# A change to a kernel

A Trainium2 kernel in raw Bass. Each change is traced through the code before it is run; then its result is given, and at the end why.

## The inputs

From the reference program:

~~~python
kernel_name = 'mk_gps_d1_gnn_r8_58dd70'
~~~

The reference program's inputs, by name, type and shape:

~~~text
x: float32 [1250, 1024]
src: int32 [40000]
dst: int32 [40000]
edge_weight: float32 [40000]
L0_gnn_W: float32 [1024, 1024]
L0_gnn_b: float32 [1024]
L0_mix_W_qkv: float32 [1024, 3072]
L0_mix_b_qkv: float32 [3072]
L0_mix_W_proj: float32 [1024, 1024]
L0_mix_b_proj: float32 [1024]
L0_ffn_router_weight: float32 [8, 1024]
L0_ffn_ff_pre_act_weight: float32 [8, 512, 1024]
L0_ffn_gate_weight: float32 [8, 512, 1024]
L0_ffn_ff_post_act_weight: float32 [8, 1024, 512]
~~~

## The kernel

This version passes the check below. Parts that the changes do not touch are left out, as marked.

~~~python
from contextlib import ExitStack, contextmanager
import concourse.bass as bass
from concourse import mybir
F32 = mybir.dt.float32
FR = mybir.dt.float32r
BF16 = mybir.dt.bfloat16
I32 = mybir.dt.int32
ALU = mybir.AluOpType
ACT = mybir.ActivationFunctionType
X = mybir.AxisListType.X
T = 1250
TT = 125
NT = T // TT
D = 1024
HC = D // 128
SC = 512
NG = 8
HG = 2
PAIRS = 4
KVW = 129
AW = 130
QCUT = [0, 418, 834, 1250]
UNITS = 2 * NT + 3 * PAIRS
NE = 40000
EC = NE // TT
BC = 8
EB = BC * TT
NBLK = EC // BC
BPG = NBLK // HG
NB = NT * NT
CHUNK = 128
NCH = -(-((NE + NB * (CHUNK - 1)) // CHUNK) // 4) * 4
BW = 129
MAGIC = 1.5 * 2.0**23
NX = 8
DFF = 512
FC = DFF // 128
CAP = 391
CAPR = CAP + 1
CA = CAPR // 4
EPS = 1.1920929e-07
LNEPS = 1e-05
class Count:
    def __init__(self, engine, sem):
        self.engine, self.sem, self.n = engine, sem, 0
    def then(self, instruction):
        instruction.then_inc(self.sem, 1)
        self.n = self.n + 1
        self.engine.wait_ge(self.sem, self.n)
    @contextmanager
    def loop(self, it, times, per):
        start = self.n
        self.n = start + it * per
        self.used = 0
        before = self.n
        inner = Body(self, before, per)
        yield inner
        assert inner.k == per, f"the body raises its semaphore {inner.k} times"
        self.n = start + times * per
class Body:
    def __init__(self, count, base, per):
        self.count, self.base, self.k = count, base, 0
    def then(self, instruction):
        instruction.then_inc(self.count.sem, 1)
        self.k += 1
        self.count.engine.wait_ge(self.count.sem, self.base + self.k)
def build(nc, x, edges_n, edges_c, w_c, wmain, bqkv, bg, wr_t, wpre, wgate, wpost, out, debug=None):
    with ExitStack() as ctx:
        names = [0]
        def at(off, shape, dt, name):
            t = nc.alloc_sbuf_tensor_at(name, shape, dt, offset=BASE + off)
            size = 4 if dt != BF16 else 2
            for n in shape[1:]:
                size *= n
            assert BASE + off + size <= nc.sbuf_usable_end, (name, BASE + off + size - nc.sbuf_usable_end)
            return t
        def sem(name):
            return ctx.enter_context(nc.semaphore(name))
        def dram(name, shape, dt=F32):
            return nc.dram_tensor(name, shape, dt).ap()
        BASE = -(-nc.sbuf_base // 32) * 32
        A = 0
        SL = A + 81920
        RAW = SL + 32768
        WR = RAW + 16384
        RR = WR + NB * BW * 4 + 16
        RR = -(-RR // 32) * 32
        xt_hi = at(A, [128, HC, T], FR, "xt_hi")
        xt_lo = at(A + 40000, [128, HC, T], FR, "xt_lo")
        s0_hi = at(SL, [128, 8, SC], FR, "s0_hi")
        s0_lo = at(SL + 16384, [128, 8, SC], FR, "s0_lo")
# ... lines 92 to 116 left out
        adj = at(WR, [TT, NB * BW], F32, "adj")
# ... lines 118 to 123 left out
        def take(nbytes):
            nonlocal o
            r = o
            o += -(-nbytes // 32) * 32
            return r
# ... lines 129 to 131 left out
        iota = at(take(500), [128, TT], F32, "iota")
# ... lines 133 to 135 left out
        offs = at(take(NCH * 4), [1, NCH], I32, "offs")
        stats = at(take(48), [TT, 2, 6], F32, "stats")
        mv = at(take(8), [TT, 2], F32, "mv")
        rstd = at(take(8), [TT, 2], F32, "rstd")
# ... lines 140 to 145 left out
        carry = at(take(4), [NB, 1], F32, "carry")
        zt = at(take(32), [TT, 2, 2, 2], F32, "zt")
        pw = at(take(4), [1, 1], F32, "pw")
        CST = o
        br = at(take(4000), [NB, 2, EB], BF16, "br")
        oht = at(take(2000), [NB, EB], BF16, "oht")
        sm = at(take(4000), [NB, EB], F32, "sm")
        RECO = o
        rec = at(take(EC * 16), [TT, EC, 4], F32, "rec")
        pk = at(take(64), [TT, 2, BC], F32, "pk")
        idx = at(take(64), [TT, 2, BC], I32, "idx")
        rs = at(take(256), [TT, 2, BC, 4], F32, "rs")
        t_b = at(take(4096), [128, 2, SC], F32, "t_b")
        e_b = at(take(4096), [128, 2, SC], F32, "e_b")
        rl = at(CST, [128, NCH, 4], F32, "rl")
        ohs = at(RECO, [128, 2, 128], F32, "ohs")
        ohd = at(RECO + 1024, [128, 2, 128], F32, "ohd")
        mvt = at(RECO + 2048, [128, 2, 128], F32, "mvt")
        y_hi = at(A, [TT, NT, D], FR, "y_hi")
        y_lo = at(A + 40960, [TT, NT, D], FR, "y_lo")
        yraw = at(RAW, [TT, 4, D], F32, "yraw")
        w_hi = at(CST, [TT, NT, TT], FR, "w_hi")
        w_lo = at(CST + 5024, [TT, NT, TT], FR, "w_lo")
        bgb = at(SL, [TT, D], F32, "bgb")
        xt2 = at(SL + 4096, [TT, 2, D], F32, "xt2")
        at2 = at(SL + 12288, [TT, 2, D], F32, "at2")
        gt2 = at(SL + 20480, [TT, 2, D], F32, "gt2")
# ... lines 173 to 176 left out
        MW = TT * NT * (NT + 1) // 2
# ... lines 178 to 199 left out
        P = ctx.enter_context(nc.psum_tensor("P", [128, 8, 512], F32))
        bkt_d = dram("bkt_d", [NE], BF16)
        hist_d = dram("hist_d", [NB])
        rec_d = dram("rec_d", [128 * NCH, 4])
# ... lines 204 to 213 left out
        act_step = sem("act_step")
# ... lines 215 to 231 left out
        w_used = sem("w_used")
        bias_in = sem("bias_in")
        bias_free = sem("bias_free")
        proj = sem("proj")
# ... lines 236 to 245 left out
        br_in = [sem(f"br_in{i}") for i in range(2)]
        br_free = sem("br_free")
        sm_ok = sem("sm_ok")
        rs_ok = sem("rs_ok")
        scat = [sem(f"scat{i}") for i in range(2)]
        ein_zero = sem("ein_zero")
        g_evac = sem("g_evac")
        y_st = [sem(f"y_st{i}") for i in range(2)]
        rl_in = sem("rl_in")
        oh_ok = sem("oh_ok")
        mv_ok = sem("mv_ok")
        oh_free = sem("oh_free")
        acc_free = sem("acc_free")
        ch_mm = sem("ch_mm")
        nrm_ok = sem("nrm_ok")
        nrm_sq = sem("nrm_sq")
        nsc_ok = sem("nsc_ok")
        y_in = [sem(f"y_in{i}") for i in range(4)]
        yh_ok = sem("yh_ok")
        yl_ok = sem("yl_ok")
        wh_ok = sem("wh_ok")
        wl_ok = sem("wl_ok")
# ... lines 268 to 311 left out
        MOE = 8 * NG
# ... lines 313 to 326 left out
        def _(sp):
            def load_group(g, first=False):
                for p in range(4):
                    if not first:
                        sp.wait_ge(lo_ok, g * 8 + 2 * p - 6)
                    sp.dma_start(raw[:, 2 * p:2 * p + 2, :], wm_v[:, g, 2 * p:2 * p + 2, :]).then_inc(raw_in[p], 16)
# ... lines 333 to 342 left out
                for j in range(PAIRS):
                    sp.wait_ge(at_evac, cg * 20 + 5 * j + 6)
                    sp.dma_start(attn_v[:, :, cg * PAIRS + j, :], sa[:, j % 2, :, :]).then_inc(sa_st[j % 2], 16)
            load_group(7)
            for g in range(2):
                with sp.Fori(0, NT // 2) as it:
                    for c in range(2):
                        sp.wait_ge(g_evac, it * 2 + (g * NT + c + 1))
                        sp.dma_start(y_v[:, it * 2 + c, g, :], t_b[0:TT, c, :]).then_inc(y_st[c], 16)
            for c in range(2):
                sp.wait_ge(scat[c], 16 + 16 * BC * NBLK // 2)
            sp.wait_ge(rs_ok, NBLK)
            sp.dma_start(rl[:, :, :], rec_d.rearrange("(p k) f -> p k f", p=128)).then_inc(rl_in, 16)
            sp.wait_ge(g_evac, 2 * NT)
            sp.dma_start(bgb[:, :], bg.partition_broadcast(TT)).then_inc(bg_in, 16)
            for c in range(2):
                sp.wait_ge(y_st[c], 16 * NT)
                sp.wait_ge(sa_st[c], 64)
            for j in range(NT):
                if j >= 4:
                    sp.wait_ge(yl_ok, j - 3)
                sp.dma_start(yraw[:, j % 4, :], yt_v[:, j, :]).then_inc(y_in[j % 4], 16)
# ... lines 365 to 386 left out
            def load_moe(e, k, src):
                for p in range(4):
                    sp.wait_ge(lo_ok, e * 24 + (MOE + 8 * k + 2 * p - 6))
                    sp.dma_start(raw[:, 2 * p:2 * p + 2, :], src[:, 2 * p:2 * p + 2, :]).then_inc(raw_in[p], 16)
# ... lines 391 to 421 left out
        def _(act):
# ... lines 423 to 427 left out
            def split_hi(g, dst, first=False, src=None):
                for s in range(8):
                    act.wait_ge(raw_in[s // 2], g * 16 + 16)
                    if not first:
                        act.wait_ge(w_used, g * 8 + (s - 7))
                    act.copy(dst[:, s, :], raw[:, s, :]).then_inc(hi_ok, 1)
            split_hi(0, s0_hi, first=True)
            with act.Fori(0, NT // 2) as it:
                for c in range(2):
                    act.wait_ge(var_ok, it * 2 + (c + 1))
                    act.activation(rstd[:, 0:1], rstd[:, 1:2], ACT.Sqrt).then_inc(std_ok, 1)
                    act.wait_ge(tr_done, it * 2 + (c + 1))
                    act.copy(xt_hi[:, :, bass.ds(it * 250 + c * TT, TT)].rearrange("p (b h) t -> p b h t", b=2),
# ... lines 441 to 447 left out
            def load_rows(cg, b):
                act.wait_ge(br_free, cg * BPG + (b + 1))
                act.dma_start(br[:, b % 2, :],
                              bkt_d[bass.ds(cg * (BPG * EB) + b * EB, EB)].partition_broadcast(NB)).then_inc(br_in[b % 2], 16)
            with act.Fori(0, HG) as cg:
                act.wait_ge(bias_free, cg + 1)
                for k in range(2):
                    act.dma_start(bkv[:, k, :], bqkv[bass.ds(cg * SC + (k + 1) * D, SC)].partition_broadcast(TT)).then_inc(bias_in, 16)
                act.dma_start(bq[:, :], bqkv[bass.ds(cg * SC, SC)].rearrange("(j p) -> p j", p=128),
                              allow_slow_non_contiguous=True).then_inc(bias_in, 16)
                for i in range(NT):
                    act.wait_ge(kv_evac, cg * 20 + (i + 1))
                    if i >= 2:
                        act.wait_ge(phik_ok, cg * NT + (i - 1))
                    act.activation(e_b[0:TT, i % 2, :], t_b[0:TT, i % 2, :], ACT.Exp).then_inc(act_step, 1)
                    act.activation(t_b[0:TT, i % 2, :], t_b[0:TT, i % 2, :], ACT.Relu).then_inc(er, 1)
                    if i == NT - 2:
                        split_hi(cg * 3 + 1, s0_hi)
# ... lines 466 to 473 left out
                for q in range(3 * PAIRS):
                    j, n = q // 3, QCUT[q % 3 + 1] - QCUT[q % 3]
                    if q == 3 * PAIRS - 1:
                        split_hi(cg * 3 + 3, s0_hi)
                    act.wait_ge(proj, cg * UNITS + (2 * NT + q + 1))
                    if q >= 2:
                        act.wait_ge(phiq_ok, cg * 12 + (q - 1))
                    act.activation(e_b[:, q % 2, 0:n], P[:, q % 4, 0:n], ACT.Exp, bias=bq[:, j:j + 1]).then_inc(act_step, 1)
                    act.activation(t_b[:, q % 2, 0:n], P[:, q % 4, 0:n], ACT.Relu, bias=bq[:, j:j + 1]).then_inc(q_evac, 1)
                    if q + 9 < BPG:
                        load_rows(cg, q + 9)
            act.wait_ge(phiq_ok, 24)
            for g in range(2):
                for i in range(NT):
                    n = g * NT + i
                    act.wait_ge(proj, HG * UNITS + n + 1)
                    if n >= 2:
                        act.wait_ge(y_st[i % 2], 16 * (n // 2))
                    act.copy(t_b[0:TT, i % 2, :], P[0:TT, n % 4, :]).then_inc(g_evac, 1)
                    if g == 0 and i == NT - 2:
                        split_hi(7, s0_hi)
            zv = ein_d.rearrange("(p r) (h n) -> p (r h) n", p=128 - 16, h=2)
            act.dma_start(zv, zero[0:112, None, :].broadcast_to([112, NX * CAPR // 112 * 2, SC])).then_inc(ein_zero, 16)
            act.wait_ge(rl_in, 16)
            with act.Fori(0, NCH // 2) as it:
                for c in range(2):
                    act.wait_ge(oh_ok, it * 2 + (c + 1))
                    act.activation(mvt[:, c, 0:TT], ohd[:, c, 0:TT], ACT.Copy, scale=rl[:, bass.ds(it * 2 + c, 1), 2]).then_inc(act_step, 1)
                    act.copy(mvt[:, c, TT:TT + 2], rl[:, bass.ds(it * 2 + c, 1), 2:4].rearrange("p a b -> p (a b)")).then_inc(mv_ok, 1)
            act.wait_ge(nrm_ok, 1)
            act.activation(nrm[:, :, :], nrm[:, :, :], ACT.Sqrt).then_inc(nrm_sq, 1)
            act.wait_ge(nsc_ok, 1)
            act.wait_ge(w_used, 8 * NG)
            for j in range(NT):
                act.wait_ge(y_in[j % 4], 16 * (j // 4 + 1))
                act.activation(y_hi[:, j, :], yraw[:, j % 4, :], ACT.Copy, scale=nsc[:, 0, j:j + 1]).then_inc(yh_ok, 1)
            def adj_hi(i, h):
                act.copy(w_hi[:, 5 * h:5 * h + 5, :],
                         adj[:, bass.ds(i * (NT * BW) + h * (5 * BW), 5 * BW)].rearrange("p (j c) -> p j c", c=BW)[:, :, 0:TT]).then_inc(wh_ok, 1)
            for h in range(2):
                adj_hi(0, h)
            with act.Fori(0, NT) as i:
                act.wait_ge(var2, i + 1)
                act.activation(rstd[:, 0:1], rstd[:, 1:2], ACT.Sqrt).then_inc(std2, 1)
            with act.Fori(0, NT // 2) as it:
                for c in range(2):
                    act.wait_ge(tr2, it * 2 + (c + 1))
                    act.copy(h2t[:, c, :, :].rearrange("p (b h) t -> p b (h t)", b=2), P[:, 2 * c:2 * c + 2, 0:500]).then_inc(h2t_ok, 1)
            act.wait_ge(dmax_ok, 1)
            act.activation(small["pr"][:, :, :], small["pr"][:, :, :], ACT.Exp).then_inc(exp_ok, 1)
# ... lines 524 to 528 left out
            def split_moe(e, k, dst):
                for s in range(8):
                    act.wait_ge(raw_in[s // 2], e * 48 + 16 * (NG + k + 1))
                    if k == 0:
                        act.wait_ge(w_used, e * 24 + (MOE - 24 + s + 1 + 0))
                    else:
                        act.wait_ge(w_used, e * 24 + (MOE - 24 + 8 * k + s + 1))
                    act.copy(dst[:, s, :], raw[:, s, :]).then_inc(hi_ok, 1)
            def ex_split_hi(e1):
                for h in range(HC):
                    act.wait_ge(etr, e1 * 8 + (h + 1))
                    act.copy(ex_hi[:, h, :], P[:, h % 2, 0:CAPR]).then_inc(exh, 1)
            act.wait_ge(lg_evac, NT)
            act.wait_ge(vb_mm, NT)
# ... lines 543 to 548 left out
            def swiglu(e):
                for m in range(FC):
                    act.wait_ge(pg_mm, e * FC + (m + 1))
                    if m >= 2:
                        act.wait_ge(gf_ok, e * FC + (m - 1))
                    act.activation(sg[:, m % 2, :], P[:, 4 + m % 2, 0:CAPR], ACT.Silu).then_inc(sg_ok, 1)
                    act.wait_ge(gf_ok, e * FC + (m + 1))
                    act.copy(g_hi[:, m, :], gf[:, m % 2, :]).then_inc(gh_ok, 1)
            def results(e):
                for u in range(0, 8, 2):
                    act.wait_ge(dn_mm, e * 8 + (u + 1))
                    act.wait_ge(eo_st[u % 4], e * 32 + 16 * (u // 4))
                    act.copy(eo[:, u % 4, :], P[0:CA, 6 + u % 2, :]).then_inc(eo_ok, 1)
            with act.Fori(0, NX - 1) as e:
                swiglu(e)
# ... lines 564 to 570 left out
        def _(pool):
# ... lines 572 to 578 left out
            nc.gpsimd.iota(iota[:, :], [[1, TT]], base=0, channel_multiplier=0,
                           allow_small_or_imprecise_dtypes=True).then_inc(const_ok, 1)
            nc.gpsimd.iota(iotap[:, :], [[1, 1]], base=0, channel_multiplier=1,
                           allow_small_or_imprecise_dtypes=True).then_inc(const_ok, 1)
            nc.gpsimd.iota(iotak[:, :], [[1, NCH]], base=0, channel_multiplier=0,
                           allow_small_or_imprecise_dtypes=True).then_inc(const_ok, 1)
            nc.gpsimd.affine_select(out=upper[:, :], in_=ones[0:NB, 0:NB], compare_op=ALU.is_ge, fill=0.0, base=0,
                                    pattern=[[1, NB]], channel_multiplier=-1).then_inc(const_ok, 1)
            nc.gpsimd.affine_select(out=lower[:, :], in_=ones[0:TT, 0:TT], compare_op=ALU.is_ge, fill=0.0, base=-1,
                                    pattern=[[-1, TT]], channel_multiplier=1).then_inc(const_ok, 1)
# ... lines 589 to 591 left out
            nc.gpsimd.affine_select(out=mask80[:, :, :], in_=mask80[:, :, :], compare_op=ALU.is_ge, fill=0.0, base=9,
                                    pattern=[[10, 8], [0, 10]], channel_multiplier=-1).then_inc(const_ok, 1)
            pool.wait_ge(const_ok, 1)
            rz = rec_d.rearrange("(p k) f -> p (k f)", p=128).rearrange("p (r n) -> p r n", r=4)
            for c in range(2):
                pool.dma_start(rz[:, 2 * c:2 * c + 2, :],
                               zero[:, None, 0:NCH].broadcast_to([128, 2, NCH])).then_inc(scat[c], 16)
            for c in range(2):
                pool.wait_ge(scat[c], 16)
            with pool.Fori(0, NBLK // 2) as it:
                for c in range(2):
                    pool.wait_ge(rs_ok, it * 2 + (c + 1))
                    pool.wait_ge(pool_step, it * 2 + (steps.n + c))
                    nc.gpsimd.tensor_tensor(pw[:, :], ones[0:1, 0:1], ones[0:1, 0:1], ALU.add).then_inc(pool_step, 1)
                    for k in range(BC):
                        pool.indirect_dma_start(out=rec_d, out_offset=bass.IndirectOffsetOnAxis(ap=idx[:, c, k:k + 1], axis=0),
                                                in_=rs[:, c, k, :], in_offset=None, bounds_check=128 * NCH - 1,
                                                oob_is_err=True).then_inc(scat[c], 16)
            with pool.Fori(0, NT // 2) as it:
                for c in range(2):
                    pool.wait_ge(res_in[c], it * 32 + 32)
                    nc.gpsimd.tensor_tensor(xt2[:, c, :], xt2[:, c, :], at2[:, c, :], ALU.add).then_inc(res_ok, 1)
            pool.wait_ge(x2_ok, NT)
            nc.gpsimd.iota(io8[:, :], [[1, NX]], base=-NX, channel_multiplier=0,
                           allow_small_or_imprecise_dtypes=True).then_inc(const_ok, 1)
            nc.gpsimd.iota(io392[:, :], [[CAPR, NX]], base=0, channel_multiplier=0,
                           allow_small_or_imprecise_dtypes=True).then_inc(const_ok, 1)
            nc.gpsimd.iota(small["left"][:, :], [[-TT, NT]], base=T - 1, channel_multiplier=-1,
                           allow_small_or_imprecise_dtypes=True).then_inc(const_ok, 1)
            pool.wait_ge(ein_zero, 16)
            pool.wait_ge(sidx_ok, 1)
            pool.wait_ge(h2_in, 16)
            for i in range(NT):
                for k in range(2):
                    pool.indirect_dma_start(out=ein_d, out_offset=bass.IndirectOffsetOnAxis(ap=sidx[:, k, i:i + 1], axis=0),
                                            in_=h2a[:, i, :], in_offset=None, bounds_check=NX * CAPR - 1,
                                            oob_is_err=False).then_inc(ein_st, 16)
            pool.wait_ge(dn_mm, NX * 8)
            for c in range(4):
                pool.wait_ge(eo_st[c], 16 * 2 * NX)
            for i in range(NT):
                if i >= 2:
                    pool.wait_ge(o_ok, i - 1)
                for k, dst in ((0, r1t), (1, r2t)):
                    pool.indirect_dma_start(out=dst[:, i % 2, :], out_offset=None, in_=eo_d,
                                            in_offset=bass.IndirectOffsetOnAxis(ap=gidx[:, k, i:i + 1], axis=0),
                                            bounds_check=NX * CAPR - 1, oob_is_err=True).then_inc(g1_in[i % 2], 16)
        @block.vector
        def _(dve):
            v = nc.vector
            steps = Count(dve, dve_step)
            def floor_div(dst, src, by, add=0.0):
                steps.then(v.tensor_scalar(dst, src, 1.0 / by, add / by - 0.498, ALU.mult, ALU.add))
                steps.then(v.tensor_scalar(dst, dst, MAGIC, MAGIC, ALU.add, ALU.subtract))
# ... lines 646 to 660 left out
            def split_lo(g, hi, lo):
                for s in range(8):
                    dve.wait_ge(hi_ok, g * 8 + (s + 1))
                    v.tensor_tensor(lo[:, s, :], raw[:, s, :], hi[:, s, :].bitcast(F32), ALU.subtract).then_inc(lo_ok, 1)
            def normalize(st, src, dst, var, std, n):
                for h in range(2):
                    ins = v.bn_stats(stats[:, h, :], src[:, h * SC:(h + 1) * SC])
                st.then(ins)
                v.memset(rstd[:, 0:1], 0.0)
                st.then(v.bn_aggr(mv[:, :], stats[:, :, :]))
                v.tensor_scalar(rstd[:, 1:2], mv[:, 1:2], LNEPS, None, ALU.add).then_inc(var, 1)
                dve.wait_ge(std, n)
                st.then(v.reciprocal(rstd[:, 0:1], rstd[:, 0:1]))
                return v.tensor_scalar(dst, src, mv[:, 0:1], rstd[:, 0:1], ALU.subtract, ALU.mult)
# ... lines 675 to 706 left out
            def places(cg, b, st):
                dve.wait_ge(br_in[b % 2], cg * (8 * BPG) + 16 * (b // 2 + 1))
                v.tensor_scalar(oht[:, :], br[:, b % 2, :], iotap[0:NB, 0:1], None, ALU.is_equal).then_inc(br_free, 1)
                dve.wait_ge(br_free, cg * BPG + (b + 3))
                dve.wait_ge(graph_mm, cg * BPG + (GM0 + b))
                st.then(v.tensor_tensor_scan(sm[:, :], oht[:, :], oht[:, :], carry[:, 0:1], ALU.add, ALU.max))
                st.then(v.tensor_copy(carry[:, :], sm[:, EB - 1:EB]))
                v.scalar_tensor_tensor(out=sm[:, :], in0=sm[:, :], scalar=base1[:, 0:1], in1=oht[:, :],
                                       op0=ALU.add, op1=ALU.mult).then_inc(sm_ok, 1)
            def records(cg, b, st):
                c = b % 2
                dve.wait_ge(graph_mm, cg * BPG + (GM0 + b + 1))
                pos = P[0:TT, 7, 256:256 + BC]
                st.then(v.tensor_scalar(pk[:, 0, :], pos, 1.0 / CHUNK, -0.498, ALU.mult, ALU.add))
                st.then(v.tensor_scalar(pk[:, 0, :], pk[:, 0, :], MAGIC, MAGIC, ALU.add, ALU.subtract))
                st.then(v.scalar_tensor_tensor(out=pk[:, 1, :], in0=pk[:, 0, :], scalar=-float(CHUNK), in1=pos,
                                               op0=ALU.mult, op1=ALU.add))
                dve.wait_ge(scat[c], cg * (8 * BPG * BC) + (16 + 16 * BC * (b // 2)))
                st.then(v.scalar_tensor_tensor(out=idx[:, c, :], in0=pk[:, 1, :], scalar=float(NCH), in1=pk[:, 0, :],
                                               op0=ALU.mult, op1=ALU.add))
                v.tensor_copy(rs[:, c, :, :], rec[:, bass.ds(cg * (BPG * BC) + b * BC, BC), :]).then_inc(rs_ok, 1)
# ... lines 728 to 742 left out
            with dve.Fori(0, HG) as cg, steps.loop(cg, HG, 2 * BPG + 4 * BPG + 2 * 20) as st:
                dve.wait_ge(bias_in, cg * 48 + 48)
                for i in range(NT):
# ... lines 746 to 749 left out
                    if i >= 1:
                        dve.wait_ge(er, cg * NT + i)
                        v.scalar_tensor_tensor(out=phik[:, i - 1, :], in0=e_b[0:TT, (i - 1) % 2, :], scalar=1.0,
                                               in1=t_b[0:TT, (i - 1) % 2, :], op0=ALU.min, op1=ALU.add).then_inc(phik_ok, 1)
                    if i == NT - 2:
                        split_lo(cg * 3 + 1, s0_hi, s0_lo)
                for i in range(NT):
                    dve.wait_ge(proj, cg * UNITS + (NT + i + 1))
                    if i >= 2:
                        dve.wait_ge(kv_mm, cg * NT + (i - 1))
                    v.tensor_tensor(vt[:, i % 2, :, 0:128], P[0:TT, (NT + i) % 4, :].rearrange("p (j c) -> p j c", j=PAIRS),
                                    bkv[:, 1, :].rearrange("p (j c) -> p j c", j=PAIRS), ALU.add).then_inc(kv_evac, 1)
                    if i == 0:
                        dve.wait_ge(er, cg * NT + NT)
                        v.scalar_tensor_tensor(out=phik[:, NT - 1, :], in0=e_b[0:TT, (NT - 1) % 2, :], scalar=1.0,
                                               in1=t_b[0:TT, (NT - 1) % 2, :], op0=ALU.min, op1=ALU.add).then_inc(phik_ok, 1)
                    if i >= 2:
                        if i >= 3:
# ... lines 768 to 789 left out
                    records(cg, q + 7, st)
                    places(cg, q + 8, st)
                    if q % 3 == 0 and j >= 1:
                        attention(cg, j - 1, st)
                records(cg, BPG - 1, st)
                attention(cg, PAIRS - 1, st)
                for c in range(2):
                    dve.wait_ge(sa_st[c], cg * 32 + 32)
                v.memset(mv[:, :], 0.0).then_inc(bias_free, 1)
            split_lo(7, s0_hi, s0_lo)
            step = NB * BW // 4
            for k in range(4):
                v.memset(adj[:, k * step:(k + 1) * step], 0.0)
            v.memset(rstd[:, 0:1], 0.0).then_inc(oh_free, 2)
            v.memset(rstd[:, 1:2], 0.0).then_inc(acc_free, 2)
            dve.wait_ge(acc_free, 2)
            dve.wait_ge(rl_in, 16)
            with dve.Fori(0, NCH // 2) as it:
                for c in range(2):
                    dve.wait_ge(oh_free, it * 2 + (c + 1))
                    v.tensor_scalar(ohs[:, c, 0:TT], iota[:, :], rl[:, bass.ds(it * 2 + c, 1), 0], None, ALU.is_equal)
                    v.tensor_scalar(ohd[:, c, 0:TT], iota[:, :], rl[:, bass.ds(it * 2 + c, 1), 1], None, ALU.is_equal).then_inc(oh_ok, 1)
                for c in range(2):
                    off = dve.value_load(offs[0:1, bass.ds(it * 2 + c, 1)], min_val=0, max_val=(NB - 1) * BW)
                    dve.wait_ge(ch_mm, it * 2 + (c + 1))
                    dve.wait_ge(acc_free, it * 2 + (c + 2))
                    blk = adj[:, bass.ds(off, BW)]
                    v.tensor_tensor(blk, blk, P[0:TT, 4 + c, 0:BW], ALU.add).then_inc(acc_free, 1)
            dve.wait_ge(acc_free, NCH + 2)
            a4 = adj[:, :].rearrange("p (d s c) -> p d s c", d=NT, s=NT)
            v.tensor_reduce(nrm[:, 0, :], a4[:, :, :, TT].rearrange("p d s -> p s d"), X, ALU.add)
            v.tensor_reduce(nrm[:, 1, :], a4[:, :, :, TT + 1].rearrange("p d s -> p s d"), X, ALU.add)
            v.tensor_reduce(nrm[:, 2, :], a4[:, :, :, TT + 2], X, ALU.add)
            steps.then(v.tensor_reduce(nrm[:, 3, :], a4[:, :, :, TT + 3], X, ALU.add))
            for k in range(4):
                ins = v.tensor_scalar(nrm[:, k, :], nrm[:, k, :], 1.0 if k % 2 else 1e-30, None, ALU.max)
            ins.then_inc(nrm_ok, 1)
            dve.wait_ge(nrm_sq, 1)
# ... lines 828 to 835 left out
            def adj_lo(i, h, k):
                dve.wait_ge(wh_ok, k)
                v.tensor_tensor(w_lo[:, 5 * h:5 * h + 5, :],
                                adj[:, bass.ds(i * (NT * BW) + h * (5 * BW), 5 * BW)].rearrange("p (j c) -> p j c", c=BW)[:, :, 0:TT],
                                w_hi[:, 5 * h:5 * h + 5, :].bitcast(F32), ALU.subtract).then_inc(wl_ok, 1)
            for h in range(2):
                adj_lo(0, h, h + 1)
            def adj_hi_dve(i, h, k):
                dve.wait_ge(wh_free, k)
                v.tensor_copy(w_hi[:, 5 * h:5 * h + 5, :],
                              adj[:, bass.ds(i * (NT * BW) + h * (5 * BW), 5 * BW)].rearrange("p (j c) -> p j c", c=BW)[:, :, 0:TT]).then_inc(wh_ok, 1)
            dve.wait_ge(bg_in, 16)
            def residual(i, c, n_res, st):
                dve.wait_ge(agg_mm, n_res)
                st.then(v.scalar_tensor_tensor(out=gt2[:, c, :], in0=P[0:TT, 2 * c:2 * c + 2, :].rearrange("p b n -> p (b n)"),
                                               scalar=nsc[:, 1, bass.ds(i, 1)], in1=bgb[:, :], op0=ALU.mult, op1=ALU.add))
                dve.wait_ge(res_ok, n_res)
                v.scalar_tensor_tensor(out=xt2[:, c, :], in0=gt2[:, c, :], scalar=0.0, in1=xt2[:, c, :],
                                       op0=ALU.max, op1=ALU.add).then_inc(x2_ok, 1)
                dve.wait_ge(x2_ok, n_res)
                normalize(st, xt2[:, c, :], at2[:, c, :], var2, std2, n_res).then_inc(h2_ok, 1)
# ... lines 857 to 873 left out
            def per_token(a):
                return a[:, :, None].broadcast_to([TT, NT, NX])
            def per_expert(a):
                return a[:, None, :].broadcast_to([TT, NT, NX])
# ... lines 878 to 956 left out
            def ex_split_lo(e1):
                for h in range(HC):
                    dve.wait_ge(exh, e1 * 8 + (h + 1))
                    v.tensor_tensor(ex_lo[:, h, :], P[:, h % 2, 0:CAPR], ex_hi[:, h, :].bitcast(F32), ALU.subtract).then_inc(exl, 1)
            def moe_lo(e, k, hi, lo):
                for q in range(8):
                    dve.wait_ge(hi_ok, e * 24 + (MOE + 8 * k + q + 1))
                    v.tensor_tensor(lo[:, q, :], raw[:, q, :], hi[:, q, :].bitcast(F32), ALU.subtract).then_inc(lo_ok, 1)
            def swiglu(e, st):
                for m in range(FC):
                    dve.wait_ge(sg_ok, e * FC + (m + 1))
                    v.tensor_tensor(gf[:, m % 2, :], sg[:, m % 2, :], P[:, 2 + m % 2, 0:CAPR], ALU.mult).then_inc(gf_ok, 1)
                    dve.wait_ge(gh_ok, e * FC + (m + 1))
                    v.tensor_tensor(g_lo[:, m, :], gf[:, m % 2, :], g_hi[:, m, :].bitcast(F32), ALU.subtract).then_inc(gl_ok, 1)
            def results(e):
                for u in range(8):
                    dve.wait_ge(dn_mm, e * 8 + (u + 1))
                    if u >= 4:
                        dve.wait_ge(eo_st[u % 4], e * 32 + 16)
                    v.tensor_copy(eo[:, u % 4, :], P[0:CA, 6 + u % 2, :]).then_inc(eo_ok, 1)
                for c in range(4):
                    dve.wait_ge(eo_st[c], e * 32 + 32)
# ... lines 979 to 1002 left out
        def _(pe):
            mm = nc.tensor.matmul
            def three(out, lh, ll, rh, rl_, first, last):
                mm(out, lh, rh, start=first, stop=False)
                mm(out, lh, rl_, start=False, stop=False)
                return mm(out, ll, rh, start=False, stop=last)
# ... lines 1009 to 1029 left out
            def positions(cg, b):
                pe.wait_ge(sm_ok, cg * BPG + (b + 1))
                for c in range(BC):
                    ins = mm(P[0:TT, 7, 256 + c:257 + c], sm[:, c * TT:(c + 1) * TT], ones[0:NB, 0:1], start=True, stop=True)
                ins.then_inc(graph_mm, 1)
            def row_tile(out, i, g, first, last):
                for s in range(8):
                    if first:
                        pe.wait_ge(lo_ok, g * 8 + (s + 1))
                    ins = three(out, xt_hi[:, s, i * TT:(i + 1) * TT], xt_lo[:, s, i * TT:(i + 1) * TT],
                                s0_hi[:, s, :], s0_lo[:, s, :], s == 0, s == 7)
                    if last and s < 7:
                        ins.then_inc(w_used, 1)
                return ins
            def kv_tile(cg, i):
                pe.wait_ge(kv_evac, cg * 20 + (NT + i + 1))
                pe.wait_ge(phik_ok, cg * NT + (i + 1))
                if i == 0:
                    pe.wait_ge(at_evac, cg * 20 + 1)
                for j in range(PAIRS):
                    ins = mm(P[:, 4 + j // 2, (j % 2) * KVW:(j % 2 + 1) * KVW], phik[:, i, j * 128:(j + 1) * 128],
                             vt[:, i % 2, j, :], start=(i == 0 and j % 2 == 0), stop=(i == NT - 1), skip_group_check=True)
                ins.then_inc(kv_mm, 1)
            def attend(cg, j):
                pe.wait_ge(phiq_ok, cg * 12 + 3 * (j + 1))
                if j == 0:
                    pe.wait_ge(kvblk_ok, cg * 8 + 8)
                for gg in range(5):
                    u = 5 * j + gg
                    if u >= 2:
                        pe.wait_ge(at_evac, cg * 20 + u)
                    for t in range(2):
                        i = 2 * gg + t
                        ins = mm(P[0:TT, 4 + u % 2, t * AW:(t + 1) * AW], phiq[:, j % 2, i * TT:(i + 1) * TT],
                                 kvblk[:, j, :], start=True, stop=True)
                    ins.then_inc(at_mm, 1)
            with pe.Fori(0, HG) as cg:
                for i in range(NT):
                    if i >= 4:
                        pe.wait_ge(kv_evac, cg * 20 + (i - 3))
                    ins = row_tile(P[0:TT, i % 4, :], i, cg * 3, i == 0, i == NT - 1)
                    ins.then_inc(proj, 1)
                    if i == NT - 1:
                        pe.wait_ge(proj, cg * UNITS + (i + 1))
                        pe.nop().then_inc(w_used, 1)
                for i in range(NT):
                    pe.wait_ge(kv_evac, cg * 20 + (NT + i - 3))
                    ins = row_tile(P[0:TT, (NT + i) % 4, :], i, cg * 3 + 1, i == 0, i == NT - 1)
                    ins.then_inc(proj, 1)
                    if i == NT - 1:
                        pe.wait_ge(proj, cg * UNITS + (NT + i + 1))
                        pe.nop().then_inc(w_used, 1)
                    if i >= 1:
                        kv_tile(cg, i - 1)
# ... lines 1084 to 1086 left out
                for q in range(3 * PAIRS):
# ... lines 1088 to 1093 left out
                    for s in range(8):
# ... lines 1095 to 1098 left out
                        if q == 3 * PAIRS - 1 and s < 7:
                            ins.then_inc(w_used, 1)
                    ins.then_inc(proj, 1)
                    if q == 3 * PAIRS - 1:
                        pe.wait_ge(proj, cg * UNITS + UNITS)
                        pe.nop().then_inc(w_used, 1)
                    positions(cg, q + 7)
                    if q % 3 == 0 and j >= 1:
                        attend(cg, j - 1)
                positions(cg, BPG - 1)
                attend(cg, PAIRS - 1)
            for g in range(2):
                for i in range(NT):
                    n = g * NT + i
                    if n >= 4:
                        pe.wait_ge(g_evac, n - 3)
                    ins = row_tile(P[0:TT, n % 4, :], i, 6 + g, i == 0, i == NT - 1)
                    ins.then_inc(proj, 1)
                    if i == NT - 1:
                        pe.wait_ge(proj, HG * UNITS + n + 1)
                        pe.nop().then_inc(w_used, 1)
            with pe.Fori(0, NCH // 2) as it:
                for c in range(2):
                    pe.wait_ge(mv_ok, it * 2 + (c + 1))
                    pe.wait_ge(acc_free, it * 2 + (c + 1))
                    mm(P[0:TT, 4 + c, 0:TT + 2], ohs[:, c, 0:TT], mvt[:, c, 0:TT + 2], start=True, stop=True)
                    mm(P[0:TT, 4 + c, TT + 2:TT + 4], ohd[:, c, 0:TT], mvt[:, c, TT:TT + 2], start=True, stop=True).then_inc(ch_mm, 1)
                    pe.wait_ge(ch_mm, it * 2 + (c + 1))
                    pe.nop().then_inc(oh_free, 1)
            def aggregate(c, it, h0):
                for j in range(NT):
                    pe.wait_ge(yl_ok, j + 1)
                    if j % 5 == 0:
                        pe.wait_ge(wl_ok, it * 4 + (2 * c + j // 5 + 1))
                    for h in range(2):
                        ins = three(P[0:TT, 2 * c + h, :], w_hi[:, j, :], w_lo[:, j, :], y_hi[:, j, h * SC:(h + 1) * SC],
                                    y_lo[:, j, h * SC:(h + 1) * SC], j == 0, j == NT - 1)
                    if j == 4:
                        ins.then_inc(wh_free, 1)
                ins.then_inc(agg_mm, 1)
            pe.wait_ge(g_evac, 2 * NT)
            with pe.Fori(0, NT // 2) as it:
                for c in range(2):
# ... lines 1142 to 1144 left out
                    pe.wait_ge(agg_mm, it * 2 + (c + 1))
                    pe.nop().then_inc(wh_free, 1)
                    pe.wait_ge(x2_ok, it * 2 + c) if False else None
            pe.wait_ge(x2_ok, NT)
# ... lines 1149 to 1179 left out
            def transposes(e1):
                pe.wait_ge(rows_in, e1 * 16 + 16)
                for h in range(HC):
                    if h >= 2:
                        pe.wait_ge(exl, e1 * 8 + (h - 1))
                    for a in range(4):
                        ins = nc.tensor.transpose(P[:, h % 2, a * CA:(a + 1) * CA], rows[:, a, h * 128:(h + 1) * 128], ident[0:CA, 0:CA])
                    ins.then_inc(etr, 1)
# ... lines 1188 to 1227 left out
def kernel(x, src, dst, edge_weight, L0_gnn_W, L0_gnn_b, L0_mix_W_qkv, L0_mix_b_qkv, L0_mix_W_proj, L0_mix_b_proj,
# ... lines 1229 to 1254 left out
    args = [nc.dram_tensor(k, a.shape, mybir.dt.from_np(a.dtype), kind="ExternalInput").ap() for k, a in arrays.items()]
    out = nc.dram_tensor("out", [T, D], F32, kind="ExternalOutput").ap()
# ... lines 1257 to 1260 left out
~~~

## The check

Each version is built for the chip and then run in the instruction-level simulator with its race detector on. The run must end, and the outputs must be finite and agree with the reference within bounds. A version can fail by a data race, a semaphore race, a deadlock, NaN or inf, wrong values, a read of memory that it has not written, or a refusal by the build. The simulator fills memory that was never written with NaN and refuses most reads of bytes that still belong to an earlier tile.

## Change 1, to the kernel above

~~~diff
--- before.py
+++ after.py
@@ -29,7 +29,11 @@
 BPG = NBLK // HG
 NB = NT * NT
 CHUNK = 128
-NCH = -(-((NE + NB * (CHUNK - 1)) // CHUNK) // 4) * 4
+CG = 4
+NCH = -(-((NE + NB * (CHUNK - 1)) // CHUNK) // 8) * 8
+NGR = NCH // CG
+GT0 = 3
+GL = (NGR - 2) // (2 * NT - GT0) // 2
 BW = 129
 MAGIC = 1.5 * 2.0**23
 NX = 8
@@ -152,15 +156,18 @@
         sm = at(take(4000), [NB, EB], F32, "sm")
         RECO = o
         rec = at(take(EC * 16), [TT, EC, 4], F32, "rec")
+        PKO = o
         pk = at(take(64), [TT, 2, BC], F32, "pk")
         idx = at(take(64), [TT, 2, BC], I32, "idx")
         rs = at(take(256), [TT, 2, BC, 4], F32, "rs")
         t_b = at(take(4096), [128, 2, SC], F32, "t_b")
+        EBO = o
         e_b = at(take(4096), [128, 2, SC], F32, "e_b")
         rl = at(CST, [128, NCH, 4], F32, "rl")
-        ohs = at(RECO, [128, 2, 128], F32, "ohs")
-        ohd = at(RECO + 1024, [128, 2, 128], F32, "ohd")
-        mvt = at(RECO + 2048, [128, 2, 128], F32, "mvt")
+        ohd = at(CST + 6656, [128, 2, CG, 128], F32, "ohd")
+        ohs = at(CST + 10752, [128, 2, CG, 128], F32, "ohs")
+        assert NCH * 16 <= 6656 and CST + 14848 <= PKO
+        mvt = at(EBO, [128, 2, CG, 128], F32, "mvt")
         y_hi = at(A, [TT, NT, D], FR, "y_hi")
         y_lo = at(A + 40960, [TT, NT, D], FR, "y_lo")
         yraw = at(RAW, [TT, 4, D], F32, "yraw")
@@ -252,10 +259,10 @@
         g_evac = sem("g_evac")
         y_st = [sem(f"y_st{i}") for i in range(2)]
         rl_in = sem("rl_in")
-        oh_ok = sem("oh_ok")
+        ohd_ok = sem("ohd_ok")
+        ohs_ok = sem("ohs_ok")
         mv_ok = sem("mv_ok")
-        oh_free = sem("oh_free")
-        acc_free = sem("acc_free")
+        adj_sum = sem("adj_sum")
         ch_mm = sem("ch_mm")
         nrm_ok = sem("nrm_ok")
         nrm_sq = sem("nrm_sq")
@@ -349,10 +356,6 @@
                     for c in range(2):
                         sp.wait_ge(g_evac, it * 2 + (g * NT + c + 1))
                         sp.dma_start(y_v[:, it * 2 + c, g, :], t_b[0:TT, c, :]).then_inc(y_st[c], 16)
-            for c in range(2):
-                sp.wait_ge(scat[c], 16 + 16 * BC * NBLK // 2)
-            sp.wait_ge(rs_ok, NBLK)
-            sp.dma_start(rl[:, :, :], rec_d.rearrange("(p k) f -> p k f", p=128)).then_inc(rl_in, 16)
             sp.wait_ge(g_evac, 2 * NT)
             sp.dma_start(bgb[:, :], bg.partition_broadcast(TT)).then_inc(bg_in, 16)
             for c in range(2):
@@ -482,24 +485,29 @@
                     act.activation(t_b[:, q % 2, 0:n], P[:, q % 4, 0:n], ACT.Relu, bias=bq[:, j:j + 1]).then_inc(q_evac, 1)
                     if q + 9 < BPG:
                         load_rows(cg, q + 9)
+            def weighted(p, n):
+                act.wait_ge(ohd_ok, n + 1)
+                act.copy(mvt[:, p, :, TT:TT + 2], rl[:, bass.ds(n * CG, CG), 2:4]).then_inc(act_step, 1)
+                for c in range(CG):
+                    act.activation(mvt[:, p, c, 0:TT], ohd[:, p, c, 0:TT], ACT.Copy,
+                                   scale=rl[:, bass.ds(n * CG + c, 1), 2]).then_inc(mv_ok, 1)
             act.wait_ge(phiq_ok, 24)
-            for g in range(2):
-                for i in range(NT):
-                    n = g * NT + i
-                    act.wait_ge(proj, HG * UNITS + n + 1)
-                    if n >= 2:
-                        act.wait_ge(y_st[i % 2], 16 * (n // 2))
-                    act.copy(t_b[0:TT, i % 2, :], P[0:TT, n % 4, :]).then_inc(g_evac, 1)
-                    if g == 0 and i == NT - 2:
-                        split_hi(7, s0_hi)
+            for n in range(2 * NT):
+                act.wait_ge(proj, HG * UNITS + n + 1)
+                if n >= 2:
+                    act.wait_ge(y_st[n % 2], 16 * (n // 2))
+                act.copy(t_b[0:TT, n % 2, :], P[0:TT, n % 4, :]).then_inc(g_evac, 1)
+                if n == GT0 - 1:
+                    for p in range(2):
+                        weighted(p, p)
+                if n >= GT0:
+                    with act.Fori(0, GL) as it:
+                        for p in range(2):
+                            weighted(p, it * 2 + (2 * GL * (n - GT0) + 2 + p))
+                if n == NT - 2:
+                    split_hi(7, s0_hi)
             zv = ein_d.rearrange("(p r) (h n) -> p (r h) n", p=128 - 16, h=2)
             act.dma_start(zv, zero[0:112, None, :].broadcast_to([112, NX * CAPR // 112 * 2, SC])).then_inc(ein_zero, 16)
-            act.wait_ge(rl_in, 16)
-            with act.Fori(0, NCH // 2) as it:
-                for c in range(2):
-                    act.wait_ge(oh_ok, it * 2 + (c + 1))
-                    act.activation(mvt[:, c, 0:TT], ohd[:, c, 0:TT], ACT.Copy, scale=rl[:, bass.ds(it * 2 + c, 1), 2]).then_inc(act_step, 1)
-                    act.copy(mvt[:, c, TT:TT + 2], rl[:, bass.ds(it * 2 + c, 1), 2:4].rearrange("p a b -> p (a b)")).then_inc(mv_ok, 1)
             act.wait_ge(nrm_ok, 1)
             act.activation(nrm[:, :, :], nrm[:, :, :], ACT.Sqrt).then_inc(nrm_sq, 1)
             act.wait_ge(nsc_ok, 1)
@@ -607,6 +615,9 @@
                         pool.indirect_dma_start(out=rec_d, out_offset=bass.IndirectOffsetOnAxis(ap=idx[:, c, k:k + 1], axis=0),
                                                 in_=rs[:, c, k, :], in_offset=None, bounds_check=128 * NCH - 1,
                                                 oob_is_err=True).then_inc(scat[c], 16)
+            for c in range(2):
+                pool.wait_ge(scat[c], 16 + 16 * BC * NBLK // 2)
+            pool.dma_start(rl[:, :, :], rec_d.rearrange("(p k) f -> p k f", p=128)).then_inc(rl_in, 16)
             with pool.Fori(0, NT // 2) as it:
                 for c in range(2):
                     pool.wait_ge(res_in[c], it * 32 + 32)
@@ -796,26 +807,35 @@
                 for c in range(2):
                     dve.wait_ge(sa_st[c], cg * 32 + 32)
                 v.memset(mv[:, :], 0.0).then_inc(bias_free, 1)
-            split_lo(7, s0_hi, s0_lo)
             step = NB * BW // 4
             for k in range(4):
                 v.memset(adj[:, k * step:(k + 1) * step], 0.0)
-            v.memset(rstd[:, 0:1], 0.0).then_inc(oh_free, 2)
-            v.memset(rstd[:, 1:2], 0.0).then_inc(acc_free, 2)
-            dve.wait_ge(acc_free, 2)
+            v.memset(rstd[:, 0:1], 0.0).then_inc(adj_sum, 2 * CG)
             dve.wait_ge(rl_in, 16)
-            with dve.Fori(0, NCH // 2) as it:
-                for c in range(2):
-                    dve.wait_ge(oh_free, it * 2 + (c + 1))
-                    v.tensor_scalar(ohs[:, c, 0:TT], iota[:, :], rl[:, bass.ds(it * 2 + c, 1), 0], None, ALU.is_equal)
-                    v.tensor_scalar(ohd[:, c, 0:TT], iota[:, :], rl[:, bass.ds(it * 2 + c, 1), 1], None, ALU.is_equal).then_inc(oh_ok, 1)
-                for c in range(2):
-                    off = dve.value_load(offs[0:1, bass.ds(it * 2 + c, 1)], min_val=0, max_val=(NB - 1) * BW)
-                    dve.wait_ge(ch_mm, it * 2 + (c + 1))
-                    dve.wait_ge(acc_free, it * 2 + (c + 2))
-                    blk = adj[:, bass.ds(off, BW)]
-                    v.tensor_tensor(blk, blk, P[0:TT, 4 + c, 0:BW], ALU.add).then_inc(acc_free, 1)
-            dve.wait_ge(acc_free, NCH + 2)
+            def one_hots(p, n):
+                for a, oh, done in ((1, ohd, ohd_ok), (0, ohs, ohs_ok)):
+                    v.tensor_tensor(oh[:, p, :, 0:TT], iota[:, None, :].broadcast_to([128, CG, TT]),
+                                    rl[:, bass.ds(n * CG, CG), a:a + 1].broadcast_to([128, CG, TT]), ALU.is_equal).then_inc(done, 1)
+            def add_blocks(p, n):
+                _, offs4 = nc.values_load_multi_w_load_instructions(offs[0:1, bass.ds(n * CG, CG)], engines=[dve.engine], min_val=0, max_val=(NB - 1) * BW)
+                dve.wait_ge(ch_mm, n + 1)
+                for c in range(CG):
+                    blk = adj[:, bass.ds(offs4[c], BW)]
+                    dve.wait_ge(adj_sum, n * CG + (2 * CG + c))
+                    v.tensor_tensor(blk, blk, P[0:TT, 4 + 2 * p + c // 2, (c % 2) * BW:(c % 2 + 1) * BW], ALU.add).then_inc(adj_sum, 1)
+            for p in range(2):
+                one_hots(p, p)
+            for k in range(2 * NT - GT0):
+                if k + GT0 == NT - 1:
+                    split_lo(7, s0_hi, s0_lo)
+                with dve.Fori(0, GL) as it:
+                    for p in range(2):
+                        n = it * 2 + (2 * GL * k + p)
+                        add_blocks(p, n)
+                        one_hots(p, n + 2)
+            for p in range(2):
+                add_blocks(p, NGR - 2 + p)
+            dve.wait_ge(adj_sum, NCH + 2 * CG)
             a4 = adj[:, :].rearrange("p (d s c) -> p d s c", d=NT, s=NT)
             v.tensor_reduce(nrm[:, 0, :], a4[:, :, :, TT].rearrange("p d s -> p s d"), X, ALU.add)
             v.tensor_reduce(nrm[:, 1, :], a4[:, :, :, TT + 1].rearrange("p d s -> p s d"), X, ALU.add)
@@ -1107,24 +1127,30 @@
                         attend(cg, j - 1)
                 positions(cg, BPG - 1)
                 attend(cg, PAIRS - 1)
-            for g in range(2):
-                for i in range(NT):
-                    n = g * NT + i
-                    if n >= 4:
-                        pe.wait_ge(g_evac, n - 3)
-                    ins = row_tile(P[0:TT, n % 4, :], i, 6 + g, i == 0, i == NT - 1)
-                    ins.then_inc(proj, 1)
-                    if i == NT - 1:
-                        pe.wait_ge(proj, HG * UNITS + n + 1)
-                        pe.nop().then_inc(w_used, 1)
-            with pe.Fori(0, NCH // 2) as it:
-                for c in range(2):
-                    pe.wait_ge(mv_ok, it * 2 + (c + 1))
-                    pe.wait_ge(acc_free, it * 2 + (c + 1))
-                    mm(P[0:TT, 4 + c, 0:TT + 2], ohs[:, c, 0:TT], mvt[:, c, 0:TT + 2], start=True, stop=True)
-                    mm(P[0:TT, 4 + c, TT + 2:TT + 4], ohd[:, c, 0:TT], mvt[:, c, TT:TT + 2], start=True, stop=True).then_inc(ch_mm, 1)
-                    pe.wait_ge(ch_mm, it * 2 + (c + 1))
-                    pe.nop().then_inc(oh_free, 1)
+            def chunk_group(p, n):
+                pe.wait_ge(ohs_ok, n + 1)
+                pe.wait_ge(adj_sum, n * CG + CG)
+                for c in range(CG):
+                    pe.wait_ge(mv_ok, n * CG + (c + 1))
+                    b, a = 4 + 2 * p + c // 2, (c % 2) * BW
+                    mm(P[0:TT, b, a:a + TT + 2], ohs[:, p, c, 0:TT], mvt[:, p, c, 0:TT + 2], start=True, stop=True)
+                    ins = mm(P[0:TT, b, a + TT + 2:a + BW], ohd[:, p, c, 0:TT], mvt[:, p, c, TT:TT + 2], start=True, stop=True)
+                ins.then_inc(ch_mm, 1)
+            for n in range(2 * NT):
+                g, i = n // NT, n % NT
+                if n >= 4:
+                    pe.wait_ge(g_evac, n - 3)
+                ins = row_tile(P[0:TT, n % 4, :], i, 6 + g, i == 0, i == NT - 1)
+                ins.then_inc(proj, 1)
+                if i == NT - 1:
+                    pe.wait_ge(proj, HG * UNITS + n + 1)
+                    pe.nop().then_inc(w_used, 1)
+                if n >= GT0:
+                    with pe.Fori(0, GL) as it:
+                        for p in range(2):
+                            chunk_group(p, it * 2 + (2 * GL * (n - GT0) + p))
+            for p in range(2):
+                chunk_group(p, NGR - 2 + p)
             def aggregate(c, it, h0):
                 for j in range(NT):
                     pe.wait_ge(yl_ok, j + 1)
~~~

### Trace

1. Hunks in order.
- Constants: NCH is rounded to 8; CG, NGR, GT0, GL are new.
- SBUF: `ohd` moves to CST+6656, `ohs` to CST+10752, `mvt` onto `e_b`, each with CG chunks per slot.
- Semaphores: `oh_ok`, `oh_free`, `acc_free` go; `ohd_ok`, `ohs_ok`, `adj_sum` come.
- SP: the `rl` load and its `scat` and `rs_ok` waits leave.
- ACT: `weighted` is interleaved with the 20 evacuations into `t_b`; `split_hi(7)` stays at n = 8.
- Pool: it now loads `rl`.
- DVE: `adj` is cleared before `split_lo(7)`, then `one_hots` and `add_blocks` over 17 short loops.
- PE: `chunk_group` writes banks 4 to 7 between row tiles.

2. Constants. (40000 + 100·127)//128 = 411, so NCH goes from 412 to 416. NGR = 104, GL = 102//17//2 = 3. The loops cover 17·6 = 102 groups, plus the last two: 104. `offs` takes 1664 bytes after padding, the same as for 1648. `rz` has rows of 416·4 split by r=4 into 416, and `zero` is broadcast elsewhere to SC = 512 columns, so `0:NCH` fits. `records` uses NCH and the bounds check 128·NCH−1, so the layout of `rec_d` follows. How `offs` is filled is left out, but padding chunks could already occur at 412, and their `rec_d` rows are zeros, adding nothing.

3. Space. From CST: br 4000, oht 2016, sm 4000, rec 5120, so PKO = CST+15136. rl ends at 6656, ohd at 10752, ohs at 14848: both halves of the assert hold. `mvt` is 2·4·128·4 = 4096 bytes, exactly `e_b`, and clear of `t_b`, which the stores still use.

4. Does Pool's load of `rl` overwrite live br, oht or sm? Pool's loop waited `rs_ok` through 40. DVE raises the last after waiting for `graph_mm` of block 39, so PE has finished with sm, and DVE's own br and oht reads precede. The load is behind `scat` ≥ 16+16·8·20 = 2576 on both semaphores, every scatter included. The Trainium skill's DMA page says the full completion count means that the data landed; the waits ask for exactly that count.

5. Who else sees `rl`? DVE waits `rl_in` before `one_hots`. ACT has no such wait now, but `act.wait_ge(ohd_ok, n + 1)` is met only by DVE instructions issued after it. ohd and ohs overwrite sm and rec: rec's last DVE read raises `rs_ok`, which Pool waited for before the load that raises `rl_in`, and sm's last PE read was awaited. mvt overwrites e_b, whose DVE readers are covered by `act.wait_ge(phiq_ok, 24)`.

6. Is `adj` cleared too early, now that the wait inside `split_lo(7)` no longer precedes it? The DVE loop ends with `attention(1, 3)` and `sa_st` waits of 64, both stores done. PE's phiq and kvblk reads are before the last `at_mm`, for which attention must wait to read PSUM; its body and the names overlaid on WR are left out. ACT's bias reads precede phiq. Nothing printed is still live. The rstd memset raises `adj_sum` by 8, and the first add waits 8.

7. Counts of `adj_sum`. Add c of group n waits 4n+8+c, precisely everything before it: n=0, c=0 gives 8; n=50, c=3 gives 211; n=103, c=3 gives 423. The final wait is 424 = 416+8. Two chunks on the same block are thus ordered, as the Vector page's same-engine read-after-write warning demands.

8. PSUM. Slot 0 uses banks 4 and 5, slot 1 banks 6 and 7; columns reach 258 of 512. PE for group n waits 4n+4, which is 8+4(n−1): adds through n−2 have completed, so the banks it writes are not being read. Group n−1, perhaps being read, is in the other pair. Group 0 waits 4, met only after DVE left its attention and position reads. Row tiles keep to banks 0 to 3. Do the repeated `start=True` matmuls harm a neighbour? The PSUM page says that the bits are cleared and not the data; every piece here is one complete matmul, so nothing accumulates.

9. Slot reuse in SBUF. `one_hots(p, n + 2)` follows `add_blocks(p, n)`, which waited `ch_mm` ≥ n+1. That completion came after `mv_ok` 4n+4, so ACT has read ohd and PE has read ohs, ohd and mvt. ACT rewrites mvt for n+2 only on `ohd_ok` n+3, behind the same DVE point. The act copy of columns 125:127 precedes the four `mv_ok` activations in ACT's strict FIFO.

10. First trips for deadlock. PE does tiles 0 to 3, then groups 0 to 5. ACT gives mvt 0,1 after n=2, and at n=3 groups 2 to 7. Group 7's one-hot comes after add 5, hence PE group 5, which PE does before tile 4. PE tile 4 needs only `g_evac` 1. It closes.

11. The crossing at split 7. PE at n=8 does groups 30 to 35; ACT at n=8 makes 32 to 37; DVE k=5 adds 30 to 35 and makes 32 to 37. DVE then waits `hi_ok` 57. ACT's `split_hi(7)` waits `w_used` 49 to 56, which PE gives in tile 9 and its nop before group 36. So ACT proceeds, DVE splits, and ACT n=9 goes on with 38 to 43. PE groups 36 and 37 are ready already; 38 waits for DVE k=6. No cycle. s0_lo is overwritten slice by slice after `w_used`. SP issues `load_group(7)` before the stores, and its `lo_ok` waits are 50 to 56, group 6.

12. End: ACT n=19 makes 98 to 103, PE runs 96 to 101, then 102 and 103; DVE adds the same. All counts meet. `y_st[n % 2]` ≥ 16·(n//2) matches the earlier i%2, because NT is even.

13. Operands. The one-hot compare has [128,4,125] for all three: iota broadcast, rl stepped by chunk, both SBUF from partition 0. The copy is [128,4,2] on both sides. Columns a:a+127 and a+127:a+129 are the old 0:127 and 127:129. All 129 read columns are written. The add reads one PSUM and one SBUF tensor, legal.

14. Later users. w_hi and w_lo over rl and ohd are written after `nsc_ok`, after 424. yraw over raw follows all `g_evac`, thus after `split_lo(7)`. SP's lost scat waits protected only rl. The ein zeroing is still issued by ACT.

15. `nc.values_load_multi_w_load_instructions` loads four registers on DVE, 34 calls in loops and two after. Whether the builder frees those registers is not shown; it remains a small build risk. `act_step` rises 104 times instead of 412, and no printed wait reads it.

16. Forecast: no fault in the printed order. The riskiest new access is PE's write of banks 4 to 7 beside DVE's adds, closed by `pe.wait_ge(adj_sum, n * CG + CG)`. A pass is expected, with the register loads and the left-out overlays as the remainder.

Verdict before the run: it passes the check (chance of passing: 80 in 100).

### Result

The version passed the check.

## Why change 1 passed

A near version deadlocked:

~~~text
DeadlockException: Deadlock detected!
simulate(): machine quiescent with 16 timeline(s) still parked — deadlock:
  Core 0: ACT waits for PE, PE waits for ACT.
  The program has branches, so an instruction said to be still to come may never run.
  Core 0: ACT is stuck at I-1859 (TensorCopy, kernel.py:436): w_used (Sem126) is 48 and must be >= 49. PE I-12054 (Matmult, kernel.py:1028) would add 1, but comes 27 instructions after I-12008, where PE is stuck; 49 more instructions would add to it.
[cut]
~~~

From that version to this one:

~~~diff
--- before.py
+++ after.py
@@ -498,6 +498,4 @@
                     act.wait_ge(y_st[n % 2], 16 * (n // 2))
                 act.copy(t_b[0:TT, n % 2, :], P[0:TT, n % 4, :]).then_inc(g_evac, 1)
-                if n == NT - 2:
-                    split_hi(7, s0_hi)
                 if n == GT0 - 1:
                     for p in range(2):
@@ -507,4 +505,6 @@
                         for p in range(2):
                             weighted(p, it * 2 + (2 * GL * (n - GT0) + 2 + p))
+                if n == NT - 2:
+                    split_hi(7, s0_hi)
             zv = ein_d.rearrange("(p r) (h n) -> p (r h) n", p=128 - 16, h=2)
             act.dma_start(zv, zero[0:112, None, :].broadcast_to([112, NX * CAPR // 112 * 2, SC])).then_inc(ein_zero, 16)
~~~

The easiest place to break is the crossing of `split_hi(7, s0_hi)` with the interleaved groups. With GL = 3, PE does groups 30 to 35 after tile 8, then tile 9. `split_hi(7)` waits `w_used` 49 to 56, which only tile 9 and the nop after it supply. At n = 7 ACT has prepared `mvt` for groups up to 31 only; 32 to 37 come from the loop at n = 8. Here that loop stands before the split, so PE gets `mv_ok` for 32 to 35, reaches tile 9 and raises `w_used`.

The near version put `if n == NT - 2: split_hi(7, s0_hi)` before the loop. ACT then waited for tile 9 while PE waited for ACT. The message says this: ACT stuck with `w_used` 48, needing 49, and the Matmult that would add 1 comes 27 instructions after PE's stopping point. That PE stood at the `mv_ok` wait of group 32 (129) is likely; the part of the message shown prints no semaphore for PE.

DVE fits the same order: its k = 5 loop makes one-hots 32 to 37 before `split_lo(7)` at k = 6. The deciding rule comes from the code: each engine meets its waits in program order, so a wait must not precede work that its own supplier needs.

On a chip. No chip run of this version is shown, and a pass in the simulator leaves that open.

The trace in hindsight. The forecast was right. Step 11 decided it: it set PE's groups 30 to 35 against ACT's 32 to 37, took the `w_used` waits 49 to 56 to tile 9 and its nop, and placed the split after ACT's loop. The near version's deadlock is at this crossing. Step 6 rested partly on left-out lines, the body of `attention` and the overlays on WR; the pass shows no checked fault there. Step 15's doubt about the register loads is settled for the build: it accepted them.

To carry over. When a producer's loop is interleaved with tiles on several engines, check that a wait for a later tile stands after the work that the tile's engine needs before reaching it, by running the crossing iteration with real group numbers.
